# Re-interleaving the ScalarE, GpSimd and VectorE schedules where attention ends and the feed-forward begins, with round 3 unrolled on ScalarE and VectorE

A Trainium2 kernel in raw Bass, reviewed for correctness before it was run.

## The reference

~~~python
import numpy as np
import jax
import jax.numpy as jnp
def _softmax(x, axis=-1):
    return jax.nn.softmax(x, axis=axis)
def _gelu(x):
    return jax.nn.gelu(x, approximate=True)
def _silu(x):
    return jax.nn.silu(x)
def _sigmoid(x):
    return jax.nn.sigmoid(x)
def _layernorm(x, axis=-1, eps=1e-05):
    m = jnp.mean(x, axis=axis, keepdims=True)
    v = jnp.var(x, axis=axis, keepdims=True)
    return (x - m) / jnp.sqrt(v + eps)
def _scatter_add(tgt, idx, src, axis=0):
    return tgt.at[idx].add(src)
def _segment_sum(src, seg, n):
    return jax.ops.segment_sum(src, seg, n)
kernel_name = 'mk_flamingo_gated_d1_seqx_r4_5f5b74'
def setup_inputs(seed: int=0):
    np.random.seed(seed)
    _w = jnp.asarray
    def _rec_inputs():
        import jax
        import jax.numpy as jnp
        _rk = jax.random.key(seed)
        x = 7.22e-05 + 1 * jax.random.normal(jax.random.fold_in(_rk, 1), (4, 512, 512), jnp.float32)
        _lenS = 512 - jax.random.randint(jax.random.fold_in(_rk, 7), (4,), 0, max(1, 512 // 4) + 1, jnp.int32)
        _lenS2 = 1024 - jax.random.randint(jax.random.fold_in(_rk, 8), (4,), 0, max(1, 1024 // 4) + 1, jnp.int32)
        _ctx_2048P = jax.random.normal(jax.random.fold_in(_rk, 11), (4, 16, 512), jnp.float32)
        _ctx_2048c = jax.random.dirichlet(jax.random.fold_in(_rk, 511), 0.3 * jnp.ones((16,), jnp.float32), (4, 1024))
        _ctx_2048t = jnp.einsum('bsk,bkd->bsd', _ctx_2048c, _ctx_2048P)
        _ctx_2048t = _ctx_2048t * jax.lax.rsqrt(jnp.mean(jnp.square(_ctx_2048t)) + 1e-12) * 0.953939
        ctx_2048 = -0.000514642 + 1.00011 * (_ctx_2048t + 0.3 * jax.random.normal(jax.random.fold_in(_rk, 611), (4, 1024, 512), jnp.float32))
        _g = jax.random.normal(jax.random.fold_in(_rk, 9001), (2, 1), jnp.float32)
        _g = jnp.sign(_g) * jnp.maximum(jnp.abs(_g), 1.0) + (_g == 0) * 1.0
        g_xattn = _g[0]
        g_ffn = _g[1]
        return (x, ctx_2048, g_xattn, g_ffn)
    x, ctx_2048, g_xattn, g_ffn = _rec_inputs()
    def _L0_xattn_setup():
        import jax, jax.numpy as jnp
        import numpy as np
        D_MODEL = 512
        NUM_HEADS = 16
        HEAD_DIM = D_MODEL // NUM_HEADS
        def _fq_sym(x, axis):
            s = jnp.max(jnp.abs(x), axis=axis, keepdims=True) / 127.0
            s = jnp.maximum(s, 1e-08)
            q = jnp.clip(jnp.round(x / s), -127.0, 127.0) * s
            return x + jax.lax.stop_gradient(q - x)
        def _fq_unsigned(x, axis):
            s = jnp.max(x, axis=axis, keepdims=True) / 255.0
            s = jnp.maximum(s, 1e-08)
            q = jnp.clip(jnp.round(x / s), 0.0, 255.0) * s
            return x + jax.lax.stop_gradient(q - x)
        key = jax.random.key(seed)
        ks = jax.random.split(key, 8)
        B, N, M, C = (2, 512, 128, D_MODEL)
        return {'x': jax.random.normal(ks[0], (B, N, C), jnp.float32), 'cond': jax.random.normal(ks[1], (B, M, C), jnp.float32), 'Wq': jax.random.normal(ks[2], (C, C), jnp.float32) * 0.02, 'bq': jnp.zeros((C,), jnp.float32), 'Wkv': jax.random.normal(ks[3], (C, 2 * C), jnp.float32) * 0.02, 'bkv': jnp.zeros((2 * C,), jnp.float32), 'Wp': jax.random.normal(ks[4], (C, C), jnp.float32) * 0.02, 'bp': jnp.zeros((C,), jnp.float32)}
    _L0_xattn_all = _L0_xattn_setup()
    _L0_xattn_in = {k: v for k, v in _L0_xattn_all.items() if k in ('Wq', 'bq', 'Wkv', 'bkv', 'Wp', 'bp')}
    del _L0_xattn_all
    def _L0_ffn_setup():
        import jax, jax.numpy as jnp
        import numpy as np
        EPS = 1e-05
        def rms_norm(x):
            return x * jax.lax.rsqrt(jnp.mean(x * x, axis=-1, keepdims=True) + EPS)
        def act_quant(x):
            scale = 127.0 / jnp.clip(jnp.max(jnp.abs(x), axis=-1, keepdims=True), 1e-05)
            q = jnp.clip(jnp.round(x * scale), -128.0, 127.0) / scale
            return x + jax.lax.stop_gradient(q - x)
        def weight_quant(w):
            scale = 1.0 / jnp.clip(jnp.mean(jnp.abs(w)), 1e-05)
            q = jnp.clip(jnp.round(w * scale), -1.0, 1.0) / scale
            return w + jax.lax.stop_gradient(q - w)
        def bitlinear158(x, w, b):
            xq = act_quant(rms_norm(x))
            wq = weight_quant(w)
            return jnp.einsum('bsd,od->bso', xq, wq) + b
        def layer_norm(x, g, b):
            mu = jnp.mean(x, axis=-1, keepdims=True)
            var = jnp.mean((x - mu) ** 2, axis=-1, keepdims=True)
            return (x - mu) * jax.lax.rsqrt(var + EPS) * g + b
        key = jax.random.key(seed)
        ks = jax.random.split(key, 3)
        d, inner = (512, 2048)
        x = jax.random.normal(ks[0], (4, 512, d), dtype=jnp.float32)
        w1 = jax.random.normal(ks[1], (inner, d), dtype=jnp.float32) * 0.02
        b1 = jnp.zeros((inner,), jnp.float32)
        ln_g = jnp.ones((inner,), jnp.float32)
        ln_b = jnp.zeros((inner,), jnp.float32)
        w2 = jax.random.normal(ks[2], (d, inner), dtype=jnp.float32) * 0.02
        b2 = jnp.zeros((d,), jnp.float32)
        return {'x': x, 'w1': w1, 'b1': b1, 'ln_g': ln_g, 'ln_b': ln_b, 'w2': w2, 'b2': b2}
    _L0_ffn_all = _L0_ffn_setup()
    _L0_ffn_in = {k: v for k, v in _L0_ffn_all.items() if k in ('w1', 'b1', 'ln_g', 'ln_b', 'w2', 'b2')}
    del _L0_ffn_all
    return {'x': x, 'ctx_2048': ctx_2048, 'g_xattn': g_xattn, 'g_ffn': g_ffn, 'L0_xattn_Wq': _L0_xattn_in['Wq'], 'L0_xattn_bq': _L0_xattn_in['bq'], 'L0_xattn_Wkv': _L0_xattn_in['Wkv'], 'L0_xattn_bkv': _L0_xattn_in['bkv'], 'L0_xattn_Wp': _L0_xattn_in['Wp'], 'L0_xattn_bp': _L0_xattn_in['bp'], 'L0_ffn_w1': _L0_ffn_in['w1'], 'L0_ffn_b1': _L0_ffn_in['b1'], 'L0_ffn_ln_g': _L0_ffn_in['ln_g'], 'L0_ffn_ln_b': _L0_ffn_in['ln_b'], 'L0_ffn_w2': _L0_ffn_in['w2'], 'L0_ffn_b2': _L0_ffn_in['b2']}
def reference(x, ctx_2048, g_xattn, g_ffn, L0_xattn_Wq, L0_xattn_bq, L0_xattn_Wkv, L0_xattn_bkv, L0_xattn_Wp, L0_xattn_bp, L0_ffn_w1, L0_ffn_b1, L0_ffn_ln_g, L0_ffn_ln_b, L0_ffn_w2, L0_ffn_b2):
    import jax
    import jax.numpy as jnp
    def _L0_xattn_ref(x, cond, Wq, bq, Wkv, bkv, Wp, bp):
        import jax, jax.numpy as jnp
        import numpy as np
        D_MODEL = 512
        NUM_HEADS = 16
        HEAD_DIM = D_MODEL // NUM_HEADS
        def _fq_sym(x, axis):
            s = jnp.max(jnp.abs(x), axis=axis, keepdims=True) / 127.0
            s = jnp.maximum(s, 1e-08)
            q = jnp.clip(jnp.round(x / s), -127.0, 127.0) * s
            return x + jax.lax.stop_gradient(q - x)
        def _fq_unsigned(x, axis):
            s = jnp.max(x, axis=axis, keepdims=True) / 255.0
            s = jnp.maximum(s, 1e-08)
            q = jnp.clip(jnp.round(x / s), 0.0, 255.0) * s
            return x + jax.lax.stop_gradient(q - x)
        B, N, C = x.shape
        H, hd = (NUM_HEADS, HEAD_DIM)
        q = (x @ Wq + bq).reshape(1, B * N, H, hd)
        kv = (cond @ Wkv + bkv).reshape(1, -1, 2, H, hd)
        k, v = (kv[:, :, 0], kv[:, :, 1])
        scale = 1.0 / np.sqrt(hd).astype(np.float32)
        q = jnp.transpose(q * scale, (0, 2, 1, 3))
        k = jnp.transpose(k, (0, 2, 1, 3))
        v = jnp.transpose(v, (0, 2, 1, 3))
        q = _fq_sym(q, axis=-1)
        k = _fq_sym(k, axis=-1)
        v = _fq_sym(v, axis=2)
        attn = jnp.einsum('bhqd,bhkd->bhqk', q, k)
        attn = jax.nn.softmax(attn.astype(jnp.float32), axis=-1)
        attn = _fq_unsigned(attn, axis=-1)
        out = jnp.einsum('bhqk,bhkd->bhqd', attn, v)
        out = jnp.transpose(out, (0, 2, 1, 3)).reshape(B, N, C)
        return out @ Wp + bp
    def _L0_ffn_ref(x, w1, b1, ln_g, ln_b, w2, b2):
        import jax, jax.numpy as jnp
        import numpy as np
        EPS = 1e-05
        def rms_norm(x):
            return x * jax.lax.rsqrt(jnp.mean(x * x, axis=-1, keepdims=True) + EPS)
        def act_quant(x):
            scale = 127.0 / jnp.clip(jnp.max(jnp.abs(x), axis=-1, keepdims=True), 1e-05)
            q = jnp.clip(jnp.round(x * scale), -128.0, 127.0) / scale
            return x + jax.lax.stop_gradient(q - x)
        def weight_quant(w):
            scale = 1.0 / jnp.clip(jnp.mean(jnp.abs(w)), 1e-05)
            q = jnp.clip(jnp.round(w * scale), -1.0, 1.0) / scale
            return w + jax.lax.stop_gradient(q - w)
        def bitlinear158(x, w, b):
            xq = act_quant(rms_norm(x))
            wq = weight_quant(w)
            return jnp.einsum('bsd,od->bso', xq, wq) + b
        def layer_norm(x, g, b):
            mu = jnp.mean(x, axis=-1, keepdims=True)
            var = jnp.mean((x - mu) ** 2, axis=-1, keepdims=True)
            return (x - mu) * jax.lax.rsqrt(var + EPS) * g + b
        h = jax.nn.silu(bitlinear158(x, w1, b1))
        h = jax.nn.gelu(h, approximate=False)
        h = layer_norm(h, ln_g, ln_b)
        return bitlinear158(h, w2, b2)
    x = x + jnp.tanh(g_xattn[0]) * _L0_xattn_ref(_layernorm(x, axis=-1), ctx_2048, L0_xattn_Wq, L0_xattn_bq, L0_xattn_Wkv, L0_xattn_bkv, L0_xattn_Wp, L0_xattn_bp)
    x = x + jnp.tanh(g_ffn[0]) * _L0_ffn_ref(_layernorm(x, axis=-1), L0_ffn_w1, L0_ffn_b1, L0_ffn_ln_g, L0_ffn_ln_b, L0_ffn_w2, L0_ffn_b2)
    return x
_drawn_inputs = setup_inputs
def setup_inputs(seed=0):
    import zlib
    import numpy as np
    out = dict(_drawn_inputs(seed))
    spreads = {'L0_xattn_bq': (0.0, 2.0),
     'L0_xattn_bkv': (0.0, 0.1),
     'L0_xattn_bp': (0.0, 0.1),
     'L0_ffn_b1': (0.0, 0.1),
     'L0_ffn_ln_g': (1.0, 0.2),
     'L0_ffn_ln_b': (0.0, 0.1),
     'L0_ffn_b2': (0.0, 0.1)}
    factors = {'L0_xattn_Wq': 4.249}
    for name, (base, spread) in spreads.items():
        noise = np.random.default_rng([zlib.crc32(name.encode()), seed]).standard_normal(out[name].shape)
        drawn = base * np.exp(spread * noise) if base else spread * noise
        out[name] = jnp.asarray(drawn.astype(out[name].dtype))
    for name, factor in factors.items():
        out[name] = (out[name] * factor).astype(out[name].dtype)
    return out
~~~

## The kernel before

This version passed the check below.

Parts that the change does not touch are left out, as marked.

~~~python
from contextlib import ExitStack
import numpy as np
import concourse.bass as bass
from concourse import mybir
F32 = mybir.dt.float32
BF16 = mybir.dt.bfloat16
FP16 = mybir.dt.float16
U16 = mybir.dt.uint16
U8 = mybir.dt.uint8
ALU = mybir.AluOpType
ACT = mybir.ActivationFunctionType
AX_X = mybir.AxisListType.X
RADD = bass.bass_isa.ReduceOp.add
P = 128
C = 512
CT = C // P
H = 16
D = C // H
ROWS = 4 * 512
KEYS = 4 * 1024
QT = ROWS // P
KT = KEYS // P
INNER = 2048
IT = INNER // P
EPS = 1e-5
QK_SCALE = float(np.float32(1.0) / np.float32(np.sqrt(D)))
ROUND = 1.5 * 2.0 ** 23
UP16S = 1536.0
LOG255 = float(np.log(255.0))
UNITS = H * QT
WIDTHS = (1536, 1536, 1024)
STARTS = (0, 1536, 3072)
WIDEST = max(WIDTHS)
NCH = len(WIDTHS)
# ... lines 35 to 49 left out
class Core:
    def __init__(self, nc, stack, stage):
        self.nc, self.stack, self.stage = nc, stack, stage
    def sb(self, name, shape, dt):
        return self.stack.enter_context(self.nc.sbuf_tensor(f"{self.stage}_{name}", shape, dt))
    def ps(self, name, shape, dt):
        return self.stack.enter_context(self.nc.psum_tensor(f"{self.stage}_{name}", shape, dt))
    def sem(self, name):
        return self.stack.enter_context(self.nc.semaphore(f"{self.stage}_{name}"))
# ... lines 59 to 75 left out
HEAD_AREA = (KEYS + ROWS) // 2
# ... lines 77 to 80 left out
IN_BUFS = 4
BLOCK = 512
KEY_BLOCKS = KEYS // BLOCK
# ... lines 84 to 96 left out
HEAD_PITCH = 3 * D
KEY_ROW = (H - 1) * HEAD_PITCH + P
def key_part(tile, a):
    return tile[:, 0:H * HEAD_PITCH].rearrange("p (h a d) -> p h a d", a=3, d=D)[:, :, a, :]
def project(nc, t, kept, o_sum, next_loads, wk, bk, wv, bp, gates, weights_in, gates_in, ctx_in, ctx_loaded, k_first, q_first):
    with ExitStack() as stack:
        c = Core(nc, stack, "pre")
        PART_BUFS = 4
        X_BUFS = 4
        TERN_BUFS = 4
        XB_BUFS = 2
# ... lines 108 to 138 left out
        W_HERE, W_SUM = KT // 4, 6
# ... lines 140 to 199 left out
        QPER, W_LAG = 6, 2
        NPER, K_STORES = 5, 2
        PER_BLOCK = BLOCK // P
        STEPS = KT + 5
        ROUND_LAG = 3
        XB_LOAD, XB_ADD, XB_STORE = -1, 0, 1
        Q_FULL = QT + 2
        Q_HEADS = 48
        NEXT_AT = (8, 9, 11, 12, 13)
# ... lines 209 to 612 left out
def attend_and_finish(nc, t, kept, o_sum, den, wp, bp, head_area, stored):
    with ExitStack() as stack:
        c = Core(nc, stack, "att")
        S_BUFS = 3
        R_BUFS = 2
        T_BUFS = 2
        C_BUFS = 4
        PIECES = 2
        HALF = KT // 2
# ... lines 622 to 632 left out
        RING = 4
# ... lines 634 to 660 left out
        K_AT, Q_AT = (1, 4, 7, 10), (2, 5, 8)
        KQ_LOADS = 16 * (len(K_AT) + len(Q_AT))
        K_PIECE = KEYS // len(K_AT)
        GROUP_UNITS, GROUPS = 4 * QT, CT
        BLOCK_UNITS, FIRST_CHUNK, LOAD_AHEAD = CT + 1, 4, 6
        QUARTER = KEYS // 4
        SCALE_AT, INTS_AT, TURN_AT = 46, 46, 9
        CHUNKS = KEY_BLOCKS * CT
        W1_AT, W2_HIGH_AT, W2_LOW_AT = 190, 222, 238
        C_LAG, V_FIRST = 2, 2
        V_LAG, O_LAG = 5, 4
        UNROLL = 2 * QT
        WP_AT, WP_SCALE = 196, (206, 208, 210, 212)
        EARLY_LOADS, EARLY_TILES = (242, 243), 4
        EARLY_PE = {(247, 0): (0, None), (248, 0): (0, 0), (248, 2): (0, 1), (249, 0): (0, 2), (249, 2): (0, 3),
# ... lines 676 to 685 left out
        PAIRS = QT // 2
        HALVES = 2
        FF_HALF = INNER // HALVES
        TURN_BUFS = 4
        ROW_BUFS = 4
        NINE = 9
        X_BUFS = 4
# ... lines 693 to 794 left out
        def pair_of(r):
            return (2 * r, 2 * r + 1) if 0 <= r < PAIRS else ()
        def both(tensor, r):
            return tensor[:, 2 * r:2 * r + 2]
        LAST, APART = PAIRS - 1, 2 * PAIRS - 5
        def out_bank(i):
            return ps_v if i >= APART and i % 2 else ps_o
        with nc.Block() as block:
            @block.sync
            def _(sp):
# ... lines 805 to 871 left out
                sp.dma_start(ln_g, t["L0_ffn_ln_g"].partition_broadcast(P)).then_inc(norm_loaded, 16)
                for r in range(1, PAIRS + 3):
                    if r == 2:
                        sp.wait_ge(pv_ready, UNITS - 2)
# ... lines 876 to 890 left out
            def _(pe):
# ... lines 892 to 1026 left out
                turn_ints(5)
                for r in range(3, PAIRS + 3):
                    mixed, fed, done = pair_of(r), pair_of(r - 1), pair_of(r - 3)
                    for i in range(2):
# ... lines 1031 to 1041 left out
            def _(act):
# ... lines 1043 to 1071 left out
                def scale_weights(k):
# ... lines 1073 to 1075 left out
                    act.activation(wp[:, k, :], wp[:, k, :], ACT.Copy, scale=kept["sv"][:, k:k + 1]).then_inc(wp_ready, 1)
                def keep_out(i):
                    act.wait_ge(out_turned, i + 1)
                    after(act, proj_ready, i)
                    act.copy(outT, ps_in).then_inc(out_kept, 1)
                def silu(i):
                    if i == 0:
                        act.wait_ge(pairs_ready, UNITS)
                    after(act, upped_2_ready, i - ROW_BUFS + 1)
                    for half in range(HALVES):
                        act.wait_ge(h_ready, HALVES * i + half + 1)
                        act.activation(rows[i % ROW_BUFS][:, half * FF_HALF:(half + 1) * FF_HALF], ps_h[half], ACT.Silu,
                                       scale=step_1[:, i:i + 1]).then_inc(silu_ready, 1)
                def gelu(i):
                    act.wait_ge(silu_ready, HALVES * (i + 1))
                    act.activation(rows[i % ROW_BUFS], rows[i % ROW_BUFS], ACT.Gelu,
                                   accum_out=h_sum[:, i:i + 1]).then_inc(gelu_ready, 1)
                def deviate(i):
                    act.wait_ge(mean_ready, i + 1)
                    after(act, dev_ready if i % 2 else y_sq_ready, i)
                    act.activation(squares, rows[i % ROW_BUFS], ACT.Square, bias=mean_neg[:, i:i + 1],
                                   accum_out=dev[:, i:i + 1]).then_inc(dev_ready, 1)
                def square(i):
                    act.wait_ge(y_ready, i + 1)
                    if i % 2:
                        act.wait_ge(y_sq_ready, i)
                    else:
                        act.wait_ge(dev_ready, i + 2)
                    act.activation(squares, rows[i % ROW_BUFS], ACT.Square, accum_out=y_sq[:, i:i + 1]).then_inc(y_sq_ready, 1)
                def centre(i):
                    act.wait_ge(mean_less_ready, i + 1)
                    after(act, upped_1_ready, i - 1)
                    act.activation(centred[i % 2], slot(i), ACT.Identity, bias=mean_less[:, i:i + 1], scale=1.0).then_inc(centred_ready, 1)
                def keep_ints(i):
                    act.wait_ge(ints_turned, i + 1)
                    after(act, h_ready, HALVES * (i - 1))
                    act.activation(ints_1[i % 2][:, :, :], ps_n[:, 0:CT, :], ACT.Copy, bias=-UP16S)
                    act.copy(inv_T[i % 2][:, :], ps_n[0:NINE, CT, :].bitcast(BF16)).then_inc(ints_kept, 1)
                act.wait_ge(const, 1)
                for g in range(UNITS):
                    if g < V_FIRST:
                        quantise_values(0, 2 * g)
                        quantise_values(0, 2 * g + 1)
                    if chunk_of(g) and chunk_of(g)[2] == CT - 1:
                        keep_values(*chunk_of(g)[0:2])
                    i = (g % GROUP_UNITS - INTS_AT) // 2
                    if g % 2 == 0 and 0 <= i < 4 and g // GROUP_UNITS + 1 < GROUPS:
                        quantise_values(g // GROUP_UNITS + 1, i)
                    if live(g - O_LAG, UNITS):
                        keep_heads(g - O_LAG)
                    if g in WP_SCALE:
                        scale_weights(WP_SCALE.index(g))
                    if g == 246:
                        keep_out(0)
                    if g == 250:
                        keep_out(1)
                    if g == 251:
                        centre(0)
                    if g == 254:
                        centre(1)
                    exponentials(g)
                keep_ints(0)
                keep_out(2)
                keep_ints(1)
                keep_heads(UNITS - 4)
                keep_out(3)
                silu(0)
                keep_heads(UNITS - 3)
                centre(2)
                centre(3)
                keep_heads(UNITS - 2)
                silu(1)
                keep_heads(UNITS - 1)
                keep_ints(2)
                keep_out(4)
                keep_ints(3)
                gelu(0)
                gelu(1)
                deviate(0)
                keep_out(5)
                deviate(1)
                silu(2)
                centre(4)
                centre(5)
                silu(3)
                square(0)
                keep_ints(4)
                keep_ints(5)
                square(1)
                gelu(2)
                gelu(3)
                deviate(2)
                deviate(3)
                for r in range(3, PAIRS + 3):
                    mixed, fed, normed = pair_of(r), pair_of(r - 1), pair_of(r - 2)
                    if mixed:
                        keep_out(mixed[0])
                    if fed:
                        silu(fed[0])
                    for i in normed:
                        square(i)
                    if mixed:
                        keep_out(mixed[1])
                        centre(mixed[0])
                    if fed:
                        silu(fed[1])
                    if r - 1 == LAST:
                        for i in fed:
                            gelu(i)
                            deviate(i)
                    else:
                        for i in fed:
                            gelu(i)
                        if fed:
                            deviate(fed[0])
                        if mixed:
                            centre(mixed[1])
                        if fed:
                            deviate(fed[1])
                    for i in mixed:
                        keep_ints(i)
            @block.gpsimd
            def _(pool):
                def lowest(g):
                    u = g % S_BUFS
                    pool.wait_ge(scaled_ready, (g + 1) * NCH)
                    after(pool, row_ready, g)
                    pool.tensor_scalar(low_row[:, :], low[u][:, 0:1], low[u][:, 1:2], low[u][:, 2:3],
                                       ALU.min, ALU.min).then_inc(low_ready, 1)
                    pool.wait_ge(low_ready, g + 1)
                    pool.tensor_scalar(bias_row[:, u:u + 1], low_row[:, :], 1.0, LOG255, ALU.mult, ALU.add).then_inc(row_ready, 1)
                def unpack_half(g, parity):
                    b = g % T_BUFS
                    pool.wait_ge(pairs_turned[b], (g // T_BUFS + 1) * 16)
                    after(pool, pv_ready, g - C_BUFS + 1)
                    bytes_now = pairsT[b][:, :, :].rearrange("p k q -> p (k q)").bitcast(U8)
                    pool.tensor_copy(probsT[g % C_BUFS][:, parity * HALF:(parity + 1) * HALF, :].rearrange("p k q -> p (k q)"),
                                     bytes_now.rearrange("p (n two) -> p two n", two=2)[:, parity, :]).then_inc(probs_ready, 1)
                def unpack(g):
                    for parity in range(PIECES):
                        unpack_half(g, parity)
                def scale_out(i):
                    pool.wait_ge(p_step_ready, 2 if i < EARLY_TILES else 4)
                    pool.wait_ge(o_kept, min(UNITS - QT + i + 1, UNITS))
                    if i == 0:
                        pool.wait_ge(scores_ready, (UNITS - QT) * NCH)
                    after(pool, out_turned, i - 1)
                    pool.tensor_tensor(heads(out_now[i % 2]), heads(slot(i)), steps[:, :, i:i + 1].to_broadcast([P, H, D]),
                                       ALU.mult).then_inc(out_scaled, 1)
                def negate_mean(i):
                    pool.wait_ge(mv_ready, i + 1)
                    pool.tensor_scalar(mean_less[:, i:i + 1], mv[:, i, 0:1], -1.0, 0.0, ALU.mult, ALU.add).then_inc(mean_less_ready, 1)
                def invert_sd(r):
                    pool.tensor_scalar(both(var, r), mv[:, 2 * r:2 * r + 2, 1], 1.0 + EPS, EPS * EPS, ALU.mult, ALU.add).then_inc(var_ready, 1)
                    pool.wait_ge(var_ready, r + 1)
                    pool.tensor_tensor(both(rstd_1, r), both(var, r), power[:, :], ALU.pow).then_inc(rstd_1_ready, 1)
                def split_inverse(r):
                    parts = inv_parts[r % 2]
                    def third(a):
                        return parts[:, :, 3 * a:3 * a + 3]
                    whole = both(step_1_inv, r).unsqueeze(2)
                    rest = [inv_rest[:, a, :].unsqueeze(2) for a in range(2)]
                    done = 4 * r
                    pool.wait_ge(row_1_math, PER_1 * (r + 1))
                    after(pool, ints_turned, 2 * (r - 1))
                    pool.tensor_copy(third(0), whole.to_broadcast([P, 2, 3])).then_inc(inv_math, 1)
                    pool.wait_ge(inv_math, done + 1)
                    pool.tensor_tensor(rest[0], whole, parts[:, :, 0:1], ALU.subtract).then_inc(inv_math, 1)
                    pool.wait_ge(inv_math, done + 2)
                    pool.tensor_copy(third(1), rest[0].to_broadcast([P, 2, 3])).then_inc(inv_math, 1)
                    pool.wait_ge(inv_math, done + 3)
                    pool.tensor_tensor(rest[1], rest[0], parts[:, :, 3:4], ALU.subtract).then_inc(inv_math, 1)
                    pool.wait_ge(inv_math, done + 4)
                    pool.tensor_copy(third(2), rest[1].to_broadcast([P, 2, 3])).then_inc(parts_ready, 1)
                def add_bias_2(i):
                    pool.wait_ge(centred_ready, i + 1)
                    pool.tensor_tensor(slot(i), slot(i), b2, ALU.add).then_inc(xb2_ready, 1)
                def mean(i):
                    pool.wait_ge(gelu_ready, i + 1)
                    pool.tensor_tensor(mean_neg[:, i:i + 1], h_sum[:, i:i + 1], inv_n[:, :], ALU.mult).then_inc(mean_ready, 1)
                def invert_dev(i):
                    pool.wait_ge(dev_ready, i + 1)
                    pool.tensor_scalar(dev_mean[:, i:i + 1], dev[:, i:i + 1], 1.0 / INNER, EPS, ALU.mult, ALU.add).then_inc(dev_mean_ready, 1)
                    pool.wait_ge(dev_mean_ready, i + 1)
                    pool.tensor_tensor(rstd_2[:, i:i + 1], dev_mean[:, i:i + 1], power[:, 0:1], ALU.pow).then_inc(rstd_2_ready, 1)
                def invert_rms(r):
                    pool.wait_ge(y_sq_ready, 2 * r + 2)
                    pool.tensor_scalar(both(y_mean, r), both(y_sq, r), 1.0 / INNER, EPS, ALU.mult, ALU.add).then_inc(y_mean_ready, 1)
                    pool.wait_ge(y_mean_ready, r + 1)
                    pool.tensor_tensor(both(rms, r), both(y_mean, r), power[:, :], ALU.pow).then_inc(rms_ready, 1)
                def invert_rms_alone(i):
                    pool.wait_ge(y_sq_ready, i + 1)
                    pool.tensor_scalar(y_mean[:, i:i + 1], y_sq[:, i:i + 1], 1.0 / INNER, EPS, ALU.mult, ALU.add).then_inc(y_mean_ready, 1)
                    pool.wait_ge(y_mean_ready, i - LAST + 1)
                    pool.tensor_tensor(rms[:, i:i + 1], y_mean[:, i:i + 1], power[:, 0:1], ALU.pow).then_inc(rms_ready, 1)
                steps = den[:, :].rearrange("p (h i) -> p h i", i=QT)
                pool.memset(power[:, :], -0.5)
                pool.memset(ones[:, :], 1.0)
                pool.memset(less[:, :], -UP16S).then_inc(fin_const, 1)
                pool.memset(inv_n[:, :], -1.0 / INNER).then_inc(fin_const, 1)
                for g in range(UNITS - 1):
                    lowest(g)
                    if live(g - C_LAG, UNITS):
                        unpack(g - C_LAG)
                    if g == 244:
                        scale_out(0)
                    if g == 246:
                        scale_out(1)
                    if g == 249:
                        negate_mean(0)
                    if g == 252:
                        scale_out(2)
                    if g == 253:
                        negate_mean(1)
                        invert_sd(0)
                    if g == 254:
                        scale_out(3)
                lowest(UNITS - 1)
                unpack_half(UNITS - 3, 0)
                split_inverse(0)
                unpack_half(UNITS - 3, 1)
                unpack(UNITS - 2)
                unpack(UNITS - 1)
                negate_mean(2)
                scale_out(4)
                negate_mean(3)
                invert_sd(1)
                split_inverse(1)
                scale_out(5)
                pool.wait_ge(pv_ready, UNITS)
                pool.memset(sum_parts, 0.0).then_inc(fin_const, 1)
                for i in range(2):
                    mean(i)
                for i in range(2):
                    invert_dev(i)
                negate_mean(4)
                scale_out(6)
                negate_mean(5)
                invert_sd(2)
                split_inverse(2)
                scale_out(7)
                invert_rms(0)
                for i in range(2, 4):
                    mean(i)
                for i in range(2, 4):
                    invert_dev(i)
                pool.wait_ge(b2_loaded, 16)
                pool.tensor_scalar(b2, b2, gate_tanh[:, 1:2], 0.0, ALU.mult, ALU.add).then_inc(gated_ready, 1)
                pool.wait_ge(gated_ready, 1)
                for i in range(4):
                    add_bias_2(i)
                for r in range(3, PAIRS + 2):
                    mixed, fed, normed = pair_of(r), pair_of(r - 1), pair_of(r - 2)
                    if mixed:
                        negate_mean(mixed[0])
                        if r + 1 < PAIRS:
                            scale_out(2 * r + 2)
                    if fed:
                        pool.wait_ge(y_ready, 2 * r - 2)
                        for i in fed:
                            add_bias_2(i)
                    if r - 2 == LAST:
                        for i in normed:
                            invert_rms_alone(i)
                    elif normed:
                        invert_rms(r - 2)
                    for i in fed:
                        mean(i)
                        if r - 1 == LAST:
                            invert_dev(i)
                    if mixed:
                        negate_mean(mixed[1])
                        invert_sd(r)
                        if r + 1 < PAIRS:
                            scale_out(2 * r + 3)
                        split_inverse(r)
                    if r - 1 != LAST:
                        for i in fed:
                            invert_dev(i)
            @block.vector
            def _(dve):
                dve.memset(round_up[:, :], ROUND).then_inc(const, 1)
                def add_mixed(i):
                    dve.wait_ge(x_loaded[i % X_BUFS], 16 * (i // X_BUFS + 1))
                    dve.wait_ge(proj_ready, i + 1)
                    dve.scalar_tensor_tensor(slot(i), mixed_bank(i), gate_tanh[:, 0:1], x_in[i % X_BUFS],
                                             ALU.mult, ALU.add).then_inc(x_ready, 1)
                    dve.wait_ge(x_ready, i + 1)
                    dve.bn_stats(stats[:, i % 2, :], slot(i)).then_inc(stats_ready, 1)
                    dve.wait_ge(stats_ready, i + 1)
                    dve.bn_aggr(mv[:, i, :], stats[:, i % 2, :]).then_inc(mv_ready, 1)
                def largest(i):
                    dve.wait_ge(centred_ready, i + 1)
                    dve.tensor_reduce(row_1[:, 0, i:i + 1], centred[i % 2], AX_X, ALU.max,
                                      apply_absolute_value=True).then_inc(max_ready, 1)
                def step_first(r):
                    done = PER_1 * r
                    part = [row_1[:, n, 2 * r:2 * r + 2] for n in range(5)]
                    dve.wait_ge(rstd_1_ready, r + 1)
                    dve.wait_ge(max_ready, 2 * r + 2)
                    dve.tensor_tensor(part[1], part[0], both(rstd_1, r), ALU.mult).then_inc(row_1_math, 1)
                    dve.wait_ge(row_1_math, done + 1)
                    dve.tensor_scalar(part[2], part[1], 1e-5, None, ALU.max).then_inc(row_1_math, 1)
                    dve.wait_ge(row_1_math, done + 2)
                    dve.tensor_scalar(both(step_1, r), part[2], w_part[:, 0:1], None, ALU.mult).then_inc(row_1_math, 1)
                    dve.reciprocal(part[3], part[2]).then_inc(row_1_math, 1)
                    dve.wait_ge(row_1_math, done + 4)
                    dve.reciprocal(both(step_1_inv, r), both(step_1, r)).then_inc(row_1_math, 1)
                    dve.scalar_tensor_tensor(part[4], part[3], 127.0, both(rstd_1, r), ALU.mult, ALU.mult).then_inc(row_1_math, 1)
                    dve.wait_ge(row_1_math, done + 6)
                def quantise_first(i):
                    after(dve, ints_turned, i - 1)
                    dve.tensor_scalar(upped_1[i % 2], centred[i % 2], row_1[:, 4, i:i + 1], UP16S,
                                      ALU.mult, ALU.add).then_inc(upped_1_ready, 1)
                def centre_row(i):
                    row = rows[i % ROW_BUFS]
                    dve.wait_ge(dev_ready, i + 1)
                    dve.scalar_tensor_tensor(row, row, mean_neg[:, i:i + 1], ln_g, ALU.add, ALU.mult).then_inc(u_ready, 1)
                def scale_row(i):
                    row = rows[i % ROW_BUFS]
                    dve.wait_ge(rstd_2_ready, i + 1)
                    dve.wait_ge(u_ready, i + 1)
                    dve.scalar_tensor_tensor(row, row, rstd_2[:, i:i + 1], ln_b, ALU.mult, ALU.add).then_inc(y_ready, 1)
                def normalise(i):
                    centre_row(i)
                    scale_row(i)
                def largest_2(i):
                    dve.wait_ge(y_ready, i + 1)
                    dve.tensor_reduce(y_max[:, i:i + 1], rows[i % ROW_BUFS], AX_X, ALU.max,
                                      apply_absolute_value=True).then_inc(y_max_ready, 1)
                def step_rows(first, stop, order, rms_done):
# ... lines 1407 to 1413 left out
                    dve.wait_ge(row_2_math, done + 2)
                    dve.reciprocal(part[2], part[1]).then_inc(row_2_math, 1)
                    dve.tensor_scalar(step_2[:, first:stop], part[1], w2_step[:, 0:1], None, ALU.mult).then_inc(row_2_math, 1)
                    dve.wait_ge(row_2_math, done + 4)
                    dve.scalar_tensor_tensor(part[3], part[2], 127.0, rms[:, first:stop], ALU.mult, ALU.mult).then_inc(row_2_math, 1)
                    dve.wait_ge(row_2_math, done + 5)
                def step_second(r):
                    step_rows(2 * r, 2 * r + 2, r, r + 1)
                def step_second_alone(i):
                    step_rows(i, i + 1, i - LAST, i - LAST + 1)
                def quantise_second(i):
                    if i >= 2:
                        dve.wait_ge(ints_2_turned[(i - 2) % TURN_BUFS], 16 * ((i - 2) // TURN_BUFS + 1))
                    dve.tensor_scalar(upped_2[i % 2], rows[i % ROW_BUFS], row_2[:, 3, i:i + 1], UP16S,
                                      ALU.mult, ALU.add).then_inc(upped_2_ready, 1)
                def result(i):
                    dve.wait_ge(xb2_ready, i + 1)
                    dve.wait_ge(out_ready, i + 1)
                    dve.scalar_tensor_tensor(slot(i), out_bank(i)[:, :], step_2[:, i:i + 1], slot(i), ALU.mult, ALU.add).then_inc(result_ready, 1)
                def scale_group(group):
                    dve.wait_ge(block_kept, block_index(group + 1, 0))
                    dve.tensor_reduce(v_largest[:, :], values[:, :], AX_X, ALU.max,
                                      apply_absolute_value=True).then_inc(scale_math, 1)
                    dve.wait_ge(scale_math, 3 * (group - 1) + 1)
                    dve.tensor_scalar(kept["sv"][:, group:group + 1], v_largest[:, :], 1.0 / 127.0, 1e-8, ALU.mult, ALU.max).then_inc(scale_math, 1)
                    dve.wait_ge(scale_math, 3 * (group - 1) + 2)
                    dve.reciprocal(kept["v_inv"][:, group:group + 1], kept["sv"][:, group:group + 1]).then_inc(scale_math, 1)
                def invert_steps(first, stop):
                    steps = den[:, :].rearrange("p (h i) -> p h i", i=QT)[:, :, first:stop]
                    done = 0 if first == 0 else 2
                    dve.wait_ge(pairs_ready, UNITS - QT + stop)
                    dve.reciprocal(steps, steps).then_inc(p_step_ready, 1)
                    dve.wait_ge(p_step_ready, done + 1)
                    dve.tensor_scalar(steps, steps, 1e-8, None, ALU.max).then_inc(p_step_ready, 1)
                for g in range(UNITS):
                    if g == 246:
                        invert_steps(0, EARLY_TILES)
                    if g == 250:
                        add_mixed(0)
                    if g == 253:
                        largest(0)
                    if g == 254:
                        add_mixed(1)
                    if g % GROUP_UNITS == SCALE_AT and g // GROUP_UNITS + 1 < GROUPS:
                        scale_group(g // GROUP_UNITS + 1)
                    u = g % S_BUFS
                    after(dve, pairs_ready, g - S_BUFS + 1)
                    for j in range(NCH):
                        dve.wait_ge(scores_ready, g * NCH + (j + 1))
                        dve.tensor_scalar(scaled[u][:, STARTS[j]:STARTS[j] + WIDTHS[j]], scores[(g * NCH + j) % 2][:, 0:WIDTHS[j]],
                                          kept["nsq"][:, g:g + 1], None, ALU.mult, ALU.min,
                                          accum_out=low[u][:, j:j + 1]).then_inc(scaled_ready, 1)
                largest(1)
                step_first(0)
                for i in pair_of(0):
                    quantise_first(i)
                invert_steps(EARLY_TILES, QT)
                add_mixed(2)
                add_mixed(3)
                largest(2)
                largest(3)
                step_first(1)
                quantise_first(2)
                quantise_first(3)
                dve.wait_ge(norm_loaded, 32)
                centre_row(0)
                add_mixed(4)
                centre_row(1)
                add_mixed(5)
                largest(4)
                scale_row(0)
                largest(5)
                step_first(2)
                quantise_first(4)
                quantise_first(5)
                scale_row(1)
                largest_2(0)
                largest_2(1)
                step_second(0)
                quantise_second(0)
                quantise_second(1)
                dve.wait_ge(fin_const, 3)
                dve.wait_ge(sums_ready, 1)
                dve.tensor_copy(sum_hi, ps_o[0:P // 2, :]).then_inc(sum_math, 1)
                dve.wait_ge(sum_math, 1)
                dve.tensor_copy(sum_parts[0:1, :], sum_hi[0:1, :]).then_inc(sum_math, 1)
                dve.tensor_tensor(sum_parts[D:D + 1, :], ps_o[D:D + 1, :], sum_hi[D:D + 1, :], ALU.subtract).then_inc(sum_math, 1)
                for r in range(3, LAST + 2):
                    mixed, normed, done = pair_of(r), pair_of(r - 2), pair_of(r - 3)
                    for i in normed:
                        normalise(i)
                    if mixed:
                        add_mixed(mixed[0])
                    for i in normed:
                        largest_2(i)
                    if normed:
                        step_second(r - 2)
                    for i in normed:
                        quantise_second(i)
                    if mixed:
                        add_mixed(mixed[1])
                        largest(mixed[0])
                    if done:
                        result(done[0])
                    if mixed:
                        largest(mixed[1])
                        step_first(r)
                        for i in mixed:
                            quantise_first(i)
                    if done:
                        result(done[1])
                older, (one, other) = pair_of(LAST - 1), pair_of(LAST)
                normalise(one)
                largest_2(one)
                centre_row(other)
                step_second_alone(one)
                quantise_second(one)
                result(older[0])
                scale_row(other)
                largest_2(other)
                result(older[1])
                step_second_alone(other)
                quantise_second(other)
                result(one)
                result(other)
def gated_layer(nc, x, ctx_2048, g_xattn, g_ffn, L0_xattn_Wq, L0_xattn_bq, L0_xattn_Wkv, L0_xattn_bkv, L0_xattn_Wp, L0_xattn_bp,
                L0_ffn_w1, L0_ffn_b1, L0_ffn_ln_g, L0_ffn_ln_b, L0_ffn_w2, L0_ffn_b2, out):
    t = {
        "x": x, "ctx_2048": ctx_2048, "g_xattn": g_xattn, "g_ffn": g_ffn,
        "L0_xattn_Wq": L0_xattn_Wq, "L0_xattn_bq": L0_xattn_bq, "L0_xattn_Wkv": L0_xattn_Wkv, "L0_xattn_bkv": L0_xattn_bkv,
        "L0_xattn_Wp": L0_xattn_Wp, "L0_xattn_bp": L0_xattn_bp,
        "L0_ffn_w1": L0_ffn_w1, "L0_ffn_b1": L0_ffn_b1, "L0_ffn_ln_g": L0_ffn_ln_g, "L0_ffn_ln_b": L0_ffn_ln_b,
        "L0_ffn_w2": L0_ffn_w2, "L0_ffn_b2": L0_ffn_b2, "out": out,
        "k_rows": nc.dram_tensor("k_rows", (KEYS, KEY_ROW), BF16, kind="Internal").ap(),
        "q_ints": nc.dram_tensor("q_ints", (H, D, ROWS), BF16, kind="Internal").ap(),
        "b1_rows": nc.dram_tensor("b1_rows", (9, INNER), BF16, kind="Internal").ap(),
        "ctx_T": nc.dram_tensor("ctx_T", (KEY_BLOCKS, P, CT, BLOCK), F32, kind="Internal").ap(),
        "xb": nc.dram_tensor("xb", (4, 512, C), F32, kind="Internal").ap(),
        "terns": nc.dram_tensor("terns", (KT, P, C), BF16, kind="Internal").ap(),
    }
    with ExitStack() as stack:
        c = Core(nc, stack, "layer")
        kept = keep_alloc(c)
        o_sum = c.sb("o_sum", [P, ROWS // P * C], F32)
        den = c.sb("den", [P, UNITS], F32)
        wp = c.sb("wp", [P, CT, C], F32)
        bp = c.sb("bp", [P, C], F32)
        gates = c.sb("gates", [P, 2], F32)
        stored = c.sem("stored")
        head_stack = stack.enter_context(ExitStack())
        first = Core(nc, head_stack, "first")
        head_area = first.sb("head_area", [P, HEAD_AREA], F32)
        k_first, q_first = head_views(head_area)
        with ExitStack() as kv_stack:
# ... lines 1568 to 1583 left out
_INS = ["x", "ctx_2048", "g_xattn", "g_ffn", "L0_xattn_Wq", "L0_xattn_bq", "L0_xattn_Wkv", "L0_xattn_bkv", "L0_xattn_Wp", "L0_xattn_bp",
        "L0_ffn_w1", "L0_ffn_b1", "L0_ffn_ln_g", "L0_ffn_ln_b", "L0_ffn_w2", "L0_ffn_b2"]
_OUTS = [((4, 512, C), "float32")]
def kernel(**inputs):
# ... lines 1588 to 1593 left out
    for name in _INS:
        a = _np.ascontiguousarray(inputs[name])
        arrays[f"in_{name}_dram"] = a
        args.append(nc.dram_tensor(f"in_{name}_dram", a.shape, _mybir.dt.from_np(a.dtype), kind="ExternalInput").ap())
    for i, (shape, dtype) in enumerate(_OUTS):
        dt = _mybir.dt.from_np(_np.dtype(dtype))
        args.append(nc.dram_tensor(f"out_{i}_dram", shape, dt, kind="ExternalOutput").ap())
# ... lines 1601 to 1604 left out
~~~

## The change

The change shortens the hand-over from attention to the feed-forward by starting the first tiles' GELU, deviation, mean and normalisation as soon as their inputs exist, not in pairs. Round 3 (tiles 6 and 7 mixed, 4 and 5 fed, 2 and 3 normalised) is written out by hand on ScalarE and VectorE, so the generic loops there start at round 4. Single-tile steps are slotted between the waits on the projection and the centring. The matching GpSimd steps before its loop are re-ordered, and the tensor and sync programs stay as they are.

~~~diff
--- before.py
+++ after.py
@@ -1141,33 +1141,47 @@
                 keep_out(3)
                 silu(0)
                 keep_heads(UNITS - 3)
                 centre(2)
+                gelu(0)
                 centre(3)
                 keep_heads(UNITS - 2)
+                deviate(0)
                 silu(1)
                 keep_heads(UNITS - 1)
                 keep_ints(2)
                 keep_out(4)
                 keep_ints(3)
-                gelu(0)
                 gelu(1)
-                deviate(0)
+                deviate(1)
+                square(0)
                 keep_out(5)
-                deviate(1)
                 silu(2)
                 centre(4)
+                square(1)
                 centre(5)
                 silu(3)
-                square(0)
+                gelu(2)
                 keep_ints(4)
                 keep_ints(5)
-                square(1)
-                gelu(2)
+                keep_out(6)
                 gelu(3)
                 deviate(2)
                 deviate(3)
-                for r in range(3, PAIRS + 3):
+                silu(4)
+                square(2)
+                keep_out(7)
+                centre(6)
+                silu(5)
+                square(3)
+                gelu(4)
+                centre(7)
+                gelu(5)
+                deviate(4)
+                deviate(5)
+                keep_ints(6)
+                keep_ints(7)
+                for r in range(4, PAIRS + 3):
                     mixed, fed, normed = pair_of(r), pair_of(r - 1), pair_of(r - 2)
                     if mixed:
                         keep_out(mixed[0])
                     if fed:
@@ -1297,34 +1311,34 @@
                 unpack(UNITS - 2)
                 unpack(UNITS - 1)
                 negate_mean(2)
                 scale_out(4)
+                mean(0)
                 negate_mean(3)
                 invert_sd(1)
                 split_inverse(1)
+                invert_dev(0)
                 scale_out(5)
                 pool.wait_ge(pv_ready, UNITS)
                 pool.memset(sum_parts, 0.0).then_inc(fin_const, 1)
-                for i in range(2):
-                    mean(i)
-                for i in range(2):
-                    invert_dev(i)
+                mean(1)
+                invert_dev(1)
                 negate_mean(4)
                 scale_out(6)
                 negate_mean(5)
                 invert_sd(2)
                 split_inverse(2)
+                invert_rms(0)
                 scale_out(7)
-                invert_rms(0)
-                for i in range(2, 4):
-                    mean(i)
-                for i in range(2, 4):
-                    invert_dev(i)
+                mean(2)
                 pool.wait_ge(b2_loaded, 16)
                 pool.tensor_scalar(b2, b2, gate_tanh[:, 1:2], 0.0, ALU.mult, ALU.add).then_inc(gated_ready, 1)
                 pool.wait_ge(gated_ready, 1)
                 for i in range(4):
                     add_bias_2(i)
+                mean(3)
+                invert_dev(2)
+                invert_dev(3)
                 for r in range(3, PAIRS + 2):
                     mixed, fed, normed = pair_of(r), pair_of(r - 1), pair_of(r - 2)
                     if mixed:
                         negate_mean(mixed[0])
@@ -1476,19 +1490,19 @@
                 quantise_first(2)
                 quantise_first(3)
                 dve.wait_ge(norm_loaded, 32)
                 centre_row(0)
+                scale_row(0)
+                largest_2(0)
                 add_mixed(4)
                 centre_row(1)
+                scale_row(1)
                 add_mixed(5)
                 largest(4)
-                scale_row(0)
                 largest(5)
                 step_first(2)
                 quantise_first(4)
                 quantise_first(5)
-                scale_row(1)
-                largest_2(0)
                 largest_2(1)
                 step_second(0)
                 quantise_second(0)
                 quantise_second(1)
@@ -1497,9 +1511,27 @@
                 dve.tensor_copy(sum_hi, ps_o[0:P // 2, :]).then_inc(sum_math, 1)
                 dve.wait_ge(sum_math, 1)
                 dve.tensor_copy(sum_parts[0:1, :], sum_hi[0:1, :]).then_inc(sum_math, 1)
                 dve.tensor_tensor(sum_parts[D:D + 1, :], ps_o[D:D + 1, :], sum_hi[D:D + 1, :], ALU.subtract).then_inc(sum_math, 1)
-                for r in range(3, LAST + 2):
+                centre_row(2)
+                scale_row(2)
+                add_mixed(6)
+                centre_row(3)
+                scale_row(3)
+                largest_2(2)
+                add_mixed(7)
+                largest(6)
+                largest(7)
+                step_first(3)
+                quantise_first(6)
+                quantise_first(7)
+                result(0)
+                largest_2(3)
+                step_second(1)
+                quantise_second(2)
+                quantise_second(3)
+                result(1)
+                for r in range(4, LAST + 2):
                     mixed, normed, done = pair_of(r), pair_of(r - 2), pair_of(r - 3)
                     for i in normed:
                         normalise(i)
                     if mixed:
~~~

## The check

The check is the build for the chip, then a run in the instruction-level simulator with its race detector on. The run must end, and the outputs must be finite and agree with the reference within bounds. The ways it can end:

A. it passes
B. a data race: two accesses to the same memory (SBUF, PSUM or DRAM) that nothing orders, a PSUM bank conflict among them
C. a semaphore race: a wait that different increments can meet, or an increment or clear that is not ordered with a wait and can change what the wait sees
D. deadlock or hang: instructions wait on each other for ever, whether the build finds the cycle, the simulator stops, or the run times out
E. NaN or inf turns up in an output or on the way
F. wrong values: finite, but they differ from the reference by more than the check allows
G. a read of memory that was never written or still holds another tile's data, or an access out of bounds
H. the build refuses the kernel: no space, an operand or instruction that the hardware rules do not allow, or a check of the builder such as low-precision accumulation
I. the chip stops the program with an error

## The review, before the run

Every handshake here is a counting semaphore on an in-order queue. The Trainium skill's PSUM page says the ScalarE, VectorE and GpSimd queues are strict FIFO, so a blocked wait holds back everything behind it. Reordering three engines while the others stay fixed therefore risks a cycle first and a race second. `after(e, s, n)` is taken to be a wait for n when n is positive, since its body is not shown.

**Checked and found safe**

- `squares` is shared by `deviate` and `square`. The order is still dev 0, dev 1, sq 0, sq 1, dev 2, dev 3, sq 2, sq 3, dev 4, dev 5. That matches `act.wait_ge(dev_ready, i + 2)` and `after(act, dev_ready if i % 2 else y_sq_ready, i)`.
- `rows` has four buffers. `silu(4)` waits for `upped_2_ready` 1 and `silu(5)` for 2. `quantise_second(0)` and `quantise_second(1)` supply these before VectorE's unrolled part.
- Normalising in place: `centre_row` waits for `dev_ready`, `scale_row` for `rstd_2_ready` and `u_ready`, and `largest_2` for `y_ready`. Moving them keeps these edges.
- `slot(i)`: `add_bias_2` waits for `centred_ready`, so ScalarE's read is over.
- `upped_1`: `quantise_first(7)` needs `ints_turned` 6, met by `turn_ints(5)` before the tensor loop.
- Towards TensorE, the relative order of `keep_out`, `silu` and `keep_ints` on ScalarE is unchanged.
- Shapes, dtypes and arithmetic are untouched.

**Rounds before 3**

- `centre(3)` needs `negate_mean(3)`, which GpSimd now runs after `mean(0)`. `mean(0)` needs `gelu(0)`, and ScalarE runs `gelu(0)` before `centre(3)`. This closes.
- `deviate(0)` needs `mean(0)`, which sits behind `scale_out(4)` and `negate_mean(2)`. Neither needs a later ScalarE step.
- `square(0)` needs `scale_row(0)` and so `invert_dev(0)`, which needs `deviate(0)`, issued earlier.
- `invert_rms(0)` needs `square(1)`, which ScalarE runs after `centre(4)`. `negate_mean(4)` precedes it on GpSimd.
- `deviate(2)` now follows `keep_out(6)`, which needs only `scale_out(6)` and the transpose.

**Round 3**

The GpSimd loop still starts at 3 and its body is unchanged. With mixed = (6, 7) and fed = (4, 5) it runs: `negate_mean(6)`, `scale_out(8)`, the wait for `y_ready` 4, `add_bias_2(4)`, `add_bias_2(5)`, `invert_rms(1)`, `mean(4)`, `mean(5)`, and only then `negate_mean(mixed[1])`, that is `negate_mean(7)`.

The new ScalarE text runs `square(3)`, `gelu(4)`, `centre(7)`, `gelu(5)`.

- `centre(7)` does `act.wait_ge(mean_less_ready, i + 1)`, so it wants 8. Only `negate_mean` raises that semaphore in the code shown, once per tile. `negate_mean(0)` to `negate_mean(6)` give 7.
- The eighth comes from `negate_mean(7)`, behind `mean(5)` in GpSimd's queue.
- `mean(5)` does `pool.wait_ge(gelu_ready, i + 1)`, so it wants 6. `gelu(0)` to `gelu(4)` give 5.
- The sixth is `gelu(5)`, behind `centre(7)` in ScalarE's queue.

ScalarE holds at `mean_less_ready` 7 of 8 and GpSimd at `gelu_ready` 5 of 6, each waiting for an instruction queued behind the other's wait. VectorE then stops in `largest(7)` at `centred_ready` 7 of 8, so `result(0)` is never issued.

The earlier loop ran both GELUs of the fed pair before `centre(mixed[1])`, so `mean(5)` could pass. The GpSimd prologue was re-ordered for the early tiles, but its round 3 was not. No timing avoids this, because both counts are fixed by program order.

A second doubt is VectorE's `result(0)`, now after `largest(7)`. If TensorE's hidden order put the second down-projection before the up-projection of tile 5, that would be another cycle. The first cycle does not depend on it.

No unordered access was found on the way to the stop. The least trusted place is `centre(7)` between `gelu(4)` and `gelu(5)` against GpSimd's round 3.

A 2%, B 2%, C 1%, D 93%, E 0.5%, F 0.5%, G 0.5%, H 0.3%, I 0.2%

Forecast: D

## The result

The version deadlocked.

~~~text
DeadlockException: Deadlock detected!
simulate(): machine quiescent with 44 timeline(s) still parked — deadlock:
  core 0 I-17629: parked on DeviceAcquire { device: Engine { engine: PE, component: WAIT_STAGE }, role: OTHER, parts: DeviceParts { mask: 65535, mode: 0 } }
  core 0 I-17629: parked on SemWait { wait: SyncWait { sync_type: semaphore, id: 248, ant_name: Some("att_result_ready"), wait_mode: sem_ge_imm, wait_value: Some(1), wait_reg: None }, receive_overhead_ns: 29 }
  core 0 I-17630: parked on DeviceAcquire { device: Engine { engine: PE, component: WAIT_STAGE }, role: OTHER, parts: DeviceParts { mask: 65535, mode: 0 } }
  core 0 I-17631: parked on DeviceAcquire { device: Engine { engine: PE, component: WAIT_STAGE }, role: OTHER, parts: DeviceParts { mask: 65535, mode: 0 } }
  core 0 I-17632: parked on DeviceAcquire { device: Engine { engine: PE, component: WAIT_STAGE }, role: OTHER, parts: DeviceParts { mask: 65535, mode: 0 } }
  core 0 I-17633: parked on DeviceAcquire { device: Engine { engine: PE, component: WAIT_STAGE }, role: OTHER, parts: DeviceParts { mask: 65535, mode: 0 } }
  core 0 I-17634: parked on DeviceAcquire { device: Engine { engine: PE, component: WAIT_STAGE }, role: OTHER, parts: DeviceParts { mask: 65535, mode: 0 } }
  core 0 I-17635: parked on DeviceAcquire { device: Engine { engine: PE, component: WAIT_STAGE }, role: OTHER, parts: DeviceParts { mask: 65535, mode: 0 } }
  core 0 I-17636: parked on DeviceAcquire { device: Engine { engine: PE, component: WAIT_STAGE }, role: OTHER, parts: DeviceParts { mask: 65535, mode: 0 } }
  core 0
~~~

## The repair

A later version passed the same check. Against the failing version:

~~~diff
--- before.py
+++ after.py
@@ -1332,19 +1332,33 @@
                 mean(2)
                 pool.wait_ge(b2_loaded, 16)
                 pool.tensor_scalar(b2, b2, gate_tanh[:, 1:2], 0.0, ALU.mult, ALU.add).then_inc(gated_ready, 1)
                 pool.wait_ge(gated_ready, 1)
                 for i in range(4):
                     add_bias_2(i)
                 mean(3)
                 invert_dev(2)
                 invert_dev(3)
-                for r in range(3, PAIRS + 2):
+                negate_mean(6)
+                scale_out(8)
+                pool.wait_ge(y_ready, 4)
+                add_bias_2(4)
+                add_bias_2(5)
+                mean(4)
+                negate_mean(7)
+                invert_sd(3)
+                split_inverse(3)
+                mean(5)
+                invert_rms(1)
+                scale_out(9)
+                invert_dev(4)
+                invert_dev(5)
+                for r in range(4, PAIRS + 2):
                     mixed, fed, normed = pair_of(r), pair_of(r - 1), pair_of(r - 2)
                     if mixed:
                         negate_mean(mixed[0])
                         if r + 1 < PAIRS:
                             scale_out(2 * r + 2)
                     if fed:
                         pool.wait_ge(y_ready, 2 * r - 2)
                         for i in fed:
                             add_bias_2(i)
~~~

## Why

**The fault.** ScalarE's new text for round 3 and GpSimd's unchanged loop body for the same round put two steps in opposite orders.

On ScalarE the new lines run, in this order, `square(3)`, `gelu(4)`, `centre(7)`, `gelu(5)`. `centre(7)` is the earlier of the last two, and `gelu(5)` is queued behind it.

On GpSimd the failing version still has `for r in range(3, PAIRS + 2):`. At r = 3, mixed is (6, 7) and fed is (4, 5). The body runs `negate_mean(6)`, `scale_out(8)`, a wait for `y_ready` 4, the two bias additions, `invert_rms(1)`, `mean(4)`, `mean(5)`, and later `negate_mean(mixed[1])`, which is `negate_mean(7)`. Here `mean(5)` is the earlier and `negate_mean(7)` is queued behind it.

**The counts.**

- `centre(7)` executes `act.wait_ge(mean_less_ready, i + 1)` and wants 8. The calls for tiles 0 to 6 have given 7. The eighth comes from `negate_mean(7)`.
- `mean(5)` executes `pool.wait_ge(gelu_ready, i + 1)` and wants 6. `gelu(0)` to `gelu(4)` have given 5. The sixth comes from `gelu(5)`.

Each missing increment stands behind the other engine's wait, so neither engine moves again.

**How this reaches the message.** VectorE runs `largest(7)` before `step_first(3)`, the two quantisations and `result(0)`. `largest(7)` waits for `centred_ready` 8, which `centre(7)` would have raised. `result(0)` is therefore never issued, and `result_ready` stays at 0. The tool shows a PE instruction parked on `att_result_ready` with wait value 1, and later PE instructions queued behind it. TensorE is a victim at the end of the chain, not a member of the cycle. The printed text breaks off before any ScalarE or GpSimd entry, so the two waits of the cycle come from the code.

**The repair.** It changes GpSimd only. Round 3 is written out there and the loop starts at 4. The line that cures the fault is `negate_mean(7)` placed after `mean(4)` and before `mean(5)`. `mean_less_ready` can then reach 8 without `gelu(5)`. `centre(7)` passes, `gelu(5)` follows, and `mean(5)` gets its sixth increment. This removes the cycle from the program order; it does not hide it from the check.

`range(4, PAIRS + 2)` is needed so that round 3 is not run twice. The calls from `negate_mean(6)` to `mean(4)` carry over the old body, apart from `invert_rms(1)`. Moving `invert_rms(1)` behind `mean(5)` is not part of the cure, since `square(3)` already precedes `centre(7)`. Nor is moving `scale_out(9)` behind `split_inverse(3)`; it already stood behind `mean(5)`.

**A second suspicion, closed.** `result(0)` now follows `largest(7)`, and TensorE waits for it at a place left out of the listing. Had that wait stood before the up-projection of tile 5, then `silu(5)`, `centre(7)` and `result(0)` would have formed another cycle. The repair leaves ScalarE, VectorE and TensorE as they were, and it passes, so no such cycle exists.

A smaller repair would be to put `gelu(5)` before `centre(7)` on ScalarE, which restores the old order of these two. It was not run. What each repositioned GpSimd line does for speed is not shown.

## On a chip

The fault would also stop a chip: both counts are fixed by program order, and the Trainium skill's PSUM page calls the ScalarE and GpSimd queues strict FIFO. Its page "Debugging Trainium Hangs" lists unsatisfiable semaphore waits as a cause of kernel hangs, with the run ending in a timeout. No chip run is shown.

## The review in hindsight

The forecast was right, and so was the cause. The deciding step was to expand GpSimd's unchanged round 3 with real tile numbers and set it beside the new ScalarE lines. That gave `mean_less_ready` at 7 of 8 and `gelu_ready` at 5 of 6. The review also followed the stop through `largest(7)` to the missing `result(0)`, whose semaphore is the one the tool names.

Its second doubt, a possible cycle through `result(0)` and the up-projection of tile 5, was stated as dependent on hidden lines. The repaired run shows there is none.

One small flaw is in "`deviate(2)` now follows `keep_out(6)`, which needs only `scale_out(6)` and the transpose." `keep_out` also executes `after(act, proj_ready, i)`, so it further depends on `proj_ready`. The repaired version, with the same ScalarE order, shows that wait is met, and the omission did not affect the forecast.

## What to carry to other kernels

When a loop round is written out by hand on some engines, expand the same round on every engine whose loop was left alone, and compare the order of each pair of steps that feed one another. If one engine runs X before Y while another waits for Y before it produces what X needs, the counts stop short on both sides whatever the timing. The instruction that a deadlock report names may be only a victim: walk back from it through the producers until the queues that hold each other, as here, or another wait that cannot be satisfied, are found.
